# A change to a kernel

A Trainium2 kernel in Tile for eight cores. Each change is traced through the code before it is run; then its result is given, and at the end why.

## The reference

~~~python
import numpy as np
import jax
import jax.numpy as jnp
def _softmax(x, axis=-1):
    return jax.nn.softmax(x, axis=axis)
def _gelu(x):
    return jax.nn.gelu(x, approximate=True)
def _silu(x):
    return jax.nn.silu(x)
def _sigmoid(x):
    return jax.nn.sigmoid(x)
def _layernorm(x, axis=-1, eps=1e-05):
    m = jnp.mean(x, axis=axis, keepdims=True)
    v = jnp.var(x, axis=axis, keepdims=True)
    return (x - m) / jnp.sqrt(v + eps)
def _scatter_add(tgt, idx, src, axis=0):
    return tgt.at[idx].add(src)
def _segment_sum(src, seg, n):
    return jax.ops.segment_sum(src, seg, n)
kernel_name = 'mk_metaformer_d1_conv_nchw512_r4_9f839a'
def setup_float32(seed: int=0):
    np.random.seed(seed)
    _w = jnp.asarray
    def _rec_inputs():
        import jax
        import jax.numpy as jnp
        _gk = jax.random.key(0)
        x = -0.0003957 + 1 * jax.random.normal(jax.random.fold_in(_gk, 1), (8, 128, 56, 56), jnp.float32)
        return x
    x = _rec_inputs()
    def _L0_conv_setup():
        import jax, jax.numpy as jnp
        import numpy as np
        KSZ = 7
        HEADS = 16
        DIM = 128
        key = jax.random.key(0)
        k0, k1, k2, k3 = jax.random.split(key, 4)
        B, C, H, W = (8, DIM, 56, 56)
        x = jax.random.normal(k0, (B, C, H, W), jnp.float32)
        qkv_w = jax.random.normal(k1, (3 * C, C), jnp.float32) * 0.02
        rpb = jax.random.normal(k2, (HEADS, 2 * KSZ - 1, 2 * KSZ - 1), jnp.float32) * 0.02
        proj_w = jax.random.normal(k3, (C, C), jnp.float32) * 0.02
        proj_b = jnp.zeros((C,), jnp.float32)
        return {'x': x, 'qkv_w': qkv_w, 'rpb': rpb, 'proj_w': proj_w, 'proj_b': proj_b}
    _L0_conv_all = _L0_conv_setup()
    _L0_conv_in = {k: v for k, v in _L0_conv_all.items() if k in ('qkv_w', 'rpb', 'proj_w', 'proj_b')}
    del _L0_conv_all
    def _L0_ffn_setup():
        import jax, jax.numpy as jnp
        import numpy as np
        TOP_K = 2
        key = jax.random.key(0)
        ks = jax.random.split(key, 6)
        B, T, C, E, H = (4, 1024, 128, 8, 512)
        x = jax.random.normal(ks[0], (B, T, C), dtype=jnp.float32)
        W_router = jax.random.normal(ks[1], (C, E), dtype=jnp.float32) * 0.02
        W1 = jax.random.normal(ks[2], (E, C, H), dtype=jnp.float32) * 0.02
        b1 = jnp.zeros((E, H), dtype=jnp.float32)
        W2 = jax.random.normal(ks[3], (E, H, C), dtype=jnp.float32) * 0.02
        b2 = jnp.zeros((E, C), dtype=jnp.float32)
        return {'x': x, 'W_router': W_router, 'W1': W1, 'b1': b1, 'W2': W2, 'b2': b2}
    _L0_ffn_all = _L0_ffn_setup()
    _L0_ffn_in = {k: v for k, v in _L0_ffn_all.items() if k in ('W_router', 'W1', 'b1', 'W2', 'b2')}
    del _L0_ffn_all
    return {'x': x, 'L0_conv_qkv_w': _L0_conv_in['qkv_w'], 'L0_conv_rpb': _L0_conv_in['rpb'], 'L0_conv_proj_w': _L0_conv_in['proj_w'], 'L0_conv_proj_b': _L0_conv_in['proj_b'], 'L0_ffn_W_router': _L0_ffn_in['W_router'], 'L0_ffn_W1': _L0_ffn_in['W1'], 'L0_ffn_b1': _L0_ffn_in['b1'], 'L0_ffn_W2': _L0_ffn_in['W2'], 'L0_ffn_b2': _L0_ffn_in['b2']}
def reference_float32(x, L0_conv_qkv_w, L0_conv_rpb, L0_conv_proj_w, L0_conv_proj_b, L0_ffn_W_router, L0_ffn_W1, L0_ffn_b1, L0_ffn_W2, L0_ffn_b2):
    import jax
    import jax.numpy as jnp
    def _L0_conv_ref(x, qkv_w, rpb, proj_w, proj_b):
        import jax, jax.numpy as jnp
        import numpy as np
        KSZ = 7
        HEADS = 16
        DIM = 128
        B, C, H, W = x.shape
        h, d = (HEADS, C // HEADS)
        scale = d ** (-0.5)
        r = KSZ // 2
        xf = x.transpose(0, 2, 3, 1)
        qkv = (xf @ qkv_w.T).reshape(B, H, W, 3, h, d).transpose(3, 0, 4, 1, 2, 5)
        q, k, v = (qkv[0] * scale, qkv[1], qkv[2])
        si = jnp.clip(jnp.arange(H) - r, 0, H - KSZ)
        sj = jnp.clip(jnp.arange(W) - r, 0, W - KSZ)
        ii = jnp.arange(H)
        jj = jnp.arange(W)
        logits = []
        for a in range(KSZ):
            ka = jnp.take(k, si + a, axis=2)
            bias_i = rpb[:, si + a - ii + (KSZ - 1)]
            for c in range(KSZ):
                kac = jnp.take(ka, sj + c, axis=3)
                bj = sj + c - jj + (KSZ - 1)
                l = jnp.einsum('bhijd,bhijd->bhij', q, kac) + bias_i[:, :, bj][None]
                logits.append(l)
        logits = jnp.stack(logits, axis=-1)
        attn = jax.nn.softmax(logits, axis=-1)
        out = jnp.zeros_like(q)
        t = 0
        for a in range(KSZ):
            va = jnp.take(v, si + a, axis=2)
            for c in range(KSZ):
                vac = jnp.take(va, sj + c, axis=3)
                out = out + attn[..., t, None] * vac
                t += 1
        out = out.transpose(0, 2, 3, 1, 4).reshape(B, H, W, C)
        y = out @ proj_w.T + proj_b
        return y.transpose(0, 3, 1, 2)
    def _L0_ffn_ref(x, W_router, W1, b1, W2, b2):
        import jax, jax.numpy as jnp
        import numpy as np
        TOP_K = 2
        B, T, C = x.shape
        E = W_router.shape[1]
        x_flat = x.reshape(B * T, C)
        logits = x_flat @ W_router
        probs = jax.nn.softmax(logits, axis=-1)
        topk_p, topk_i = jax.lax.top_k(probs, TOP_K)
        topk_p = topk_p / topk_p.sum(axis=-1, keepdims=True)
        combine = (jax.nn.one_hot(topk_i, E, dtype=x_flat.dtype) * topk_p[..., None]).sum(axis=1)
        out = jnp.zeros_like(x_flat)
        for e in range(E):
            h = jax.nn.relu(x_flat @ W1[e] + b1[e])
            y = h @ W2[e] + b2[e]
            out = out + combine[:, e:e + 1] * y
        return out.reshape(B, T, C)
    def _gn(v, G=32, eps=1e-05):
        B_, C_, H_, W_ = v.shape
        g = v.reshape(B_, G, C_ // G, H_, W_)
        m = jnp.mean(g, axis=(2, 3, 4), keepdims=True)
        s = jnp.var(g, axis=(2, 3, 4), keepdims=True)
        return ((g - m) / jnp.sqrt(s + eps)).reshape(v.shape)
    def _ln_c(v, eps=1e-06):
        m = jnp.mean(v, axis=1, keepdims=True)
        s = jnp.var(v, axis=1, keepdims=True)
        return (v - m) / jnp.sqrt(s + eps)
    def _ln_t(v, eps=1e-05):
        m = jnp.mean(v, axis=-1, keepdims=True)
        s = jnp.var(v, axis=-1, keepdims=True)
        return (v - m) / jnp.sqrt(s + eps)
    def _to_tokens(v):
        B_, C_, H_, W_ = v.shape
        return v.reshape(B_, C_, H_ * W_).transpose(0, 2, 1)
    def _from_tokens(t, like):
        B_, C_, H_, W_ = like.shape
        return t.transpose(0, 2, 1).reshape(B_, C_, H_, W_)
    x = x + _L0_conv_ref(_ln_c(x), L0_conv_qkv_w, L0_conv_rpb, L0_conv_proj_w, L0_conv_proj_b)
    t = _to_tokens(x)
    t = t + _L0_ffn_ref(_ln_t(t), L0_ffn_W_router, L0_ffn_W1, L0_ffn_b1, L0_ffn_W2, L0_ffn_b2)
    x = _from_tokens(t, x)
    return x
_drawn_inputs = setup_float32
def setup_float32(seed=0):
    import zlib
    import numpy as np
    out = dict(_drawn_inputs(seed))
    spreads = {'L0_conv_proj_b': (0.0, 0.1), 'L0_ffn_b1': (0.0, 0.376), 'L0_ffn_b2': (0.0, 0.1)}
    factors = {'L0_conv_qkv_w': 5.569, 'L0_conv_rpb': 8.0, 'L0_conv_proj_w': 5.564}
    for name, (base, spread) in spreads.items():
        noise = np.random.default_rng([zlib.crc32(name.encode()), seed]).standard_normal(out[name].shape)
        drawn = base * np.exp(spread * noise) if base else spread * noise
        out[name] = jnp.asarray(drawn.astype(out[name].dtype))
    for name, factor in factors.items():
        out[name] = (out[name] * factor).astype(out[name].dtype)
    return out
def setup_inputs():
    return {k: jnp.asarray(v).astype(jnp.bfloat16) for k, v in setup_float32(0).items()}
def reference(**inputs):
    out = reference_float32(**{k: v.astype(jnp.float32) for k, v in inputs.items()})
    return jax.tree.map(lambda v: v.astype(jnp.bfloat16), out)
~~~

## The kernel

This version passes the check below.

~~~python
import contextlib
import numpy as np
import ml_dtypes
from concourse import mybir
import concourse.bass as bass
from collections import deque
BF = mybir.dt.bfloat16
F32 = mybir.dt.float32
AF = mybir.ActivationFunctionType
ALU = mybir.AluOpType
AX = mybir.AxisListType
RED_MAX = bass.bass_isa.ReduceOp.max
STARTS = [5 * i for i in range(10)]
QR = [(0, 8)] + [(5 * i + 3, 5 * i + 8) for i in range(1, 9)] + [(48, 56)]
QW = [(0, 8), (3, 8), (3, 11)]
def ctype(i):
    return 0 if i == 0 else (2 if i == 9 else 1)
def input_shard_spec():
    return {"x": (("core_a", "core_b", "hbm"), None, None, None)}
KCOLS = {}
def consts(nc):
    parts = []
    def put(name, m):
        m = m.reshape(128, -1)
        off = sum(p.shape[1] for p in parts)
        KCOLS[name] = (off, m.shape[1])
        parts.append(m.astype(np.float32))
    put("ident", np.eye(128))
    put("cen", np.eye(128) - 1.0 / 128)
    put("ones", np.full((128, 1), 1.0 / 128))
    e4 = np.zeros((128, 4, 32))
    for h in range(4):
        e4[:, h, 8 * h:8 * h + 8] = 1
    put("e4", e4)
    drop = np.eye(128)
    drop[127, :] = -1
    drop[:, 127] = 0
    put("drop", drop)
    b16 = np.zeros((128, 16))
    b16[np.arange(128), np.arange(128) // 8] = 1
    put("b16", b16)
    put("one1", np.ones((128, 128)))
    mk = np.zeros((11, 11, 11, 11))
    for q in range(11):
        s = min(max(q - 3, 0), 4)
        for r in range(11):
            t = min(max(r - 3, 0), 4)
            mk[s:s + 7, t:t + 7, q, r] = 1
    put("mk", np.concatenate([mk.reshape(121, 121), np.zeros((7, 121))], 0))
    big = np.concatenate(parts, 1)
    f = np.zeros((128, 20), np.float32)
    for p in range(128):
        f[p, (p % 32) // 8] = 8 ** -0.5
    f[:, 8] = 1e-6
    f[:, 9] = 1e-5
    f[:127, 10] = 1
    f[127, 11] = 1
    f[:, 12:20] = np.arange(8)
    return nc.inline_tensor(big.astype(ml_dtypes.bfloat16), "k_big"), nc.inline_tensor(f, "k_f")
SEC_MID = [[0, 1, 2], [3, 4, 5, 6], [7, 8, 9]]
NRM_MID = [2, 1]
SEC_EDGE = [[0, 1], [2, 3, 4], [5, 6, 7], [8, 9]]
NRM_EDGE = [2, 2]
GUARD = 32.0
def runs(sec):
    out = []
    for b in sec:
        if out and ctype(out[-1][0]) == ctype(b):
            out[-1].append(b)
        else:
            out.append([b])
    return out
def width(b):
    return QR[b][1] - QR[b][0]
def kernel(tc, ins, outs):
    nc = tc.nc
    x_d, wqkv_d, rpb_d = ins["x"], ins["L0_conv_qkv_w"], ins["L0_conv_rpb"]
    wp_d, pb_d = ins["L0_conv_proj_w"], ins["L0_conv_proj_b"]
    wr_d, w1_d, b1_d = ins["L0_ffn_W_router"], ins["L0_ffn_W1"], ins["L0_ffn_b1"]
    w2_d, b2_d = ins["L0_ffn_W2"], ins["L0_ffn_b2"]
    out_d = outs[0]
    kbig, kf_d = consts(nc)
    NCH, CH = 7, 448
    stk = contextlib.ExitStack()
    with stk:
        per = stk.enter_context(tc.sbuf_pool(name="per", bufs=1))
        wk = stk.enter_context(tc.sbuf_pool(name="wk", bufs=2))
        evp = stk.enter_context(tc.sbuf_pool(name="ev", bufs=3))
        wk1 = stk.enter_context(tc.sbuf_pool(name="wk1", bufs=1))
        ptp = stk.enter_context(tc.sbuf_pool(name="pt", bufs=4))
        bigp = stk.enter_context(tc.psum_pool(name="big", bufs=2))
        odp = stk.enter_context(tc.psum_pool(name="od", bufs=1))
        pyp = stk.enter_context(tc.psum_pool(name="py", bufs=1))
        msp = stk.enter_context(tc.psum_pool(name="ms", bufs=2))
        xb = per.tile([128, 3136], BF, name="xb")
        xv = x_d[0].rearrange("c h w -> c (h w)")
        kb = per.tile([128, kbig.shape[1]], BF, name="kb")
        kf = per.tile([128, 20], F32, name="kf")
        wraw = per.tile([128, 4, 128], BF, name="wraw")
        KS = KCOLS["mk"][0]
        PADF, PADB, RW = 128, 192, 2776
        rscr = nc.dram_tensor("rpb_scr", [1, PADF + 2704 + PADB], BF)
        nc.sync.dma_start(out=kb[:, 0:KS], in_=kbig[:, 0:KS])
        nc.sync.dma_start(out=xb[:, 0:896], in_=xv[:, 0:896])
        nc.scalar.dma_start(out=rscr[:, PADF:PADF + 2704], in_=rpb_d[:, :, :].rearrange("(o h) a b -> o (h a b)", o=1))
        nc.sync.dma_start(out=wraw[:, 0:3, :], in_=wqkv_d[:, :].rearrange("(t o) i -> o t i", t=3))
        zpad = per.tile([1, PADB], BF, name="zpad")
        nc.vector.memset(zpad[:], 0.0)
        nc.scalar.dma_start(out=rscr[:, 0:PADF], in_=zpad[:, 0:PADF])
        nc.scalar.dma_start(out=rscr[:, PADF + 2704:], in_=zpad[:])
        nc.scalar.preload_act_table_set("natural_log_exp_and_others")
        nc.sync.dma_start(out=kf[:], in_=kf_d[:, :])
        rpt = per.tile([16, 169], BF, name="rpt")
        nc.sync.dma_start(out=rpt[:], in_=rpb_d[:, :, :].rearrange("h a b -> h (a b)"))
        pb = per.tile([128, 1], BF, name="pb")
        with nc.allow_non_contiguous_dma("small"):
            nc.sync.dma_start(out=pb[:], in_=pb_d[:].rearrange("(p o) -> p o", o=1))
        pbf = per.tile([128, 1], F32, name="pbf")
        rsh = per.tile([128, RW], BF, name="rsh")
        for ky in range(11):
            src = rscr[:, PADF - 72 + 13 * ky:PADF - 72 + 13 * ky + RW]
            src = bass.AP(tensor=src.tensor, offset=src.offset, ap=[[1, 11], [1, RW]])
            (nc.sync, nc.scalar)[ky % 2].dma_start(out=rsh[11 * ky:11 * ky + 11, :], in_=src)
        nc.sync.dma_start(out=wraw[:, 3, :], in_=wp_d[:, :])
        nc.sync.dma_start(out=kb[:, KS:], in_=kbig[:, KS:])
        nc.sync.dma_start(out=xb[:, 896:1792], in_=xv[:, 896:1792])
        nc.sync.dma_start(out=xb[:, 1792:3136], in_=xv[:, 1792:3136])
        def K(name):
            o, n = KCOLS[name]
            return kb[:, o:o + n]
        ident, cen, ones, drop, b16, one1 = K("ident"), K("cen"), K("ones"), K("drop"), K("b16"), K("one1")
        sel = per.tile([8, 8, 128], BF, name="sel")
        nc.vector.tensor_copy(sel[:], ident[0:8, 0:8].rearrange("p (e o) -> p e o", o=1).to_broadcast([8, 8, 128]))
        e4 = K("e4").rearrange("p (h c) -> p h c", h=4)
        mk = K("mk")
        w1 = per.tile([128, 8, 512], BF, name="w1")
        w127 = [evp.tile([128, 8, CH], BF, name="ev")[:].rearrange("p a b -> p (a b)")[:, 0:2048].rearrange("p (e h) -> p e h", e=4) for _ in range(2)]
        w2 = per.tile([128, 8, 4, 128], BF, name="w2")
        nc.sync.dma_start(out=w1[:], in_=w1_d[:, :, :].rearrange("e c h -> c e h"))
        s = w1_d[0, 127:128, :]
        for k in range(2):
            nc.sync.dma_start(out=w127[k], in_=bass.AP(tensor=s.tensor, offset=s.offset + k * 4 * 128 * 512, ap=[[0, 128], [128 * 512, 4], [1, 512]]))
        for e in range(8):
            nc.sync.dma_start(out=w2[:, e], in_=w2_d[e].rearrange("(t p) c -> p t c", p=128))
        b2 = per.tile([8, 128], BF, name="b2")
        nc.sync.dma_start(out=b2[:], in_=b2_d[:, :])
        wrr = per.tile([128, 8], BF, name="wrr")
        nc.sync.dma_start(out=wrr[:], in_=wr_d[:, :])
        nc.gpsimd.tensor_copy(pbf[:], pb[:])
        vps = [per.tile([128, 10, 4, 128], BF, name=f"vp{i}") for i in range(2)]
        for v in vps:
            nc.gpsimd.memset(v[:], 0.0)
        wT = per.tile([128, 4, 128], BF, name="wT")
        wm = wk.tile([128, 3, 1], F32, name="wm")
        wc = wk1.tile([128, 4, 128], BF, name="wc")
        nc.vector.tensor_reduce(wm[:], wraw[:, 0:3, :], axis=AX.X, op=ALU.add)
        nc.vector.tensor_scalar(wm[:], wm[:], -1.0 / 128, None, op0=ALU.mult)
        nc.vector.tensor_tensor(wc[:, 0:3], wraw[:, 0:3, :], wm[:].to_broadcast([128, 3, 128]), op=ALU.add)
        tp = msp.tile([128, 3, 128], BF, name="ms")
        for t in range(3):
            nc.tensor.transpose(tp[:, t], wc[:, t, :], ident)
        nc.scalar.copy(wT[:, 0:3], tp[:])
        def proj_weight():
            nc.vector.tensor_copy(wc[:, 3, :].rearrange("p (j h d) -> p h j d", h=4, j=4), wraw[:, 3, :].rearrange("p (h j d) -> p h j d", h=4, j=4))
            tp = msp.tile([128, 128], BF, name="ms")
            nc.tensor.transpose(tp[:], wc[:, 3, :], ident)
            nc.scalar.copy(wT[:, 3], tp[:])
        def rstd_a(src, c0, n, pool=None, nm="ms"):
            T = 4 * n
            s = slice(c0 * CH, (c0 + n) * CH)
            sq = wk1.tile([128, 5 * CH], BF, name="sq")
            (nc.gpsimd if n == 5 else nc.vector).tensor_mul(sq[:, 0:n * CH], src[:, s], src[:, s])
            st = (pool or msp).tile([128, T, 2], F32, name=nm)
            for t in range(T):
                u = c0 * CH + 112 * t
                nc.tensor.matmul(st[0:112, t, 0:1], src[:, u:u + 112], ones, start=True, stop=True)
                nc.tensor.matmul(st[0:112, t, 1:2], sq[:, 112 * t:112 * t + 112], ones, start=True, stop=True)
            return st
        def rstd_b(st, n, ei):
            T = 4 * n
            P = slice(0, 112)
            sv = wk.tile([128, 20, 2], F32, name="sv")
            v = wk.tile([128, 20], F32, name="var")
            hi = wk.tile([128, 20], BF, name="hi")
            nc.vector.tensor_copy(sv[P, 0:T], st[P])
            nc.vector.tensor_mul(v[P, 0:T], sv[P, 0:T, 0], sv[P, 0:T, 0])
            nc.vector.tensor_sub(v[P, 0:T], sv[P, 0:T, 1], v[P, 0:T])
            nc.vector.tensor_scalar(v[P, 0:T], v[P, 0:T], 0.0, None, op0=ALU.max)
            nc.scalar.activation(v[P, 0:T], v[P, 0:T], AF.Ln, bias=kf[P, 8 + ei:9 + ei])
            nc.scalar.activation(hi[P, 0:T], v[P, 0:T], AF.Exp, scale=-0.5)
            return hi
        def rstd_c(hi, src, dst, c, cl):
            rb = msp.tile([128, CH], F32, name="ms")
            for t in range(4):
                nc.tensor.matmul(rb[:, 112 * t:112 * t + 112], hi[0:112, 4 * cl + t:4 * cl + t + 1].to_broadcast([112, 128]),
                                 ident[0:112, 0:112], start=True, stop=True)
            nc.vector.tensor_mul(dst, src[:, c * CH:c * CH + CH], rb[:])
        x1 = per.tile([128, 3136], BF, name="x1")
        kts = per.tile([128, 10, 616], BF, name="kts")
        xns = per.tile([128, 10, 616], BF, name="xns")
        qbd = per.tile([128, 4, 3136], BF, name="qbd")
        rmx = [per.tile([128, 2], BF, name=f"rmx{i}") for i in range(4)]
        safe = [per.tile([128, 1], F32, name=f"safe{i}") for i in range(4)]
        fl = [per.tile([1, 1], BF, name=f"fl{i}") for i in range(4)]
        rok = per.tile([1, 1], F32, name="rok")
        GR = [(0, 2), (2, 3), (5, 2)]
        NM = {}
        def strips(t, o):
            a = t[:, o:o + 1]
            return bass.AP(tensor=a.tensor, offset=a.offset, ap=[list(a.ap[0]), [5, 10], [56, 8], [1, 11]])
        def pre_qk(c, xn):
            s = slice(c * CH, c * CH + CH)
            ps = bigp.tile([128, 2, 512], F32, name="big")
            for t in range(2):
                nc.tensor.matmul(ps[:, t, 0:CH], wT[:, t, :], xn[:], start=True, stop=True)
            qk_ = wk.tile([128, 2, CH], BF, name="qk")
            kd = kts[:, :, 88 * c:88 * c + 88].rearrange("p b (r x) -> p b r x", r=8)
            xd = xns[:, :, 88 * c:88 * c + 88].rearrange("p b (r x) -> p b r x", r=8)
            sqs = wk.tile([128, 2, CH], BF, name="sqs")
            if c < 2:
                nc.scalar.copy(qk_[:, 0], ps[:, 0, 0:CH])
                nc.vector.tensor_copy(xd, strips(xn, 0))
                nc.scalar.copy(kd, strips(ps[:, 1], 0))
            else:
                nc.scalar.copy(qk_[:], ps[:, :, 0:CH])
                nc.gpsimd.tensor_copy(kd, strips(qk_[:, 1], 0))
                nc.vector.tensor_copy(xd, strips(xn, 0))
            for h in range(4):
                nc.vector.tensor_scalar(qbd[:, h, s], qk_[:, 0], kf[:, h:h + 1], None, op0=ALU.mult)
            if c < 2:
                nc.scalar.activation(sqs[:, 1], ps[:, 1, 0:CH], AF.Square)
                nc.vector.tensor_mul(sqs[:, 0], qk_[:, 0], qk_[:, 0])
            else:
                nc.vector.tensor_mul(sqs[:], qk_[:], qk_[:])
            return sqs
        def norms(c, sqs):
            g = 0 if c < 2 else (1 if c < 5 else 2)
            if c == GR[g][0]:
                NM[g] = pyp.tile([128, 2, 12, 16], F32, name="py")
            for t in range(4):
                for k in range(2):
                    nc.tensor.matmul(NM[g][0:112, k, 4 * (c - GR[g][0]) + t, :], sqs[:, k, 112 * t:112 * t + 112], b16, start=True, stop=True)
        def guard(g):
            n = GR[g][1]
            P = slice(0, 112)
            nc.vector.tensor_reduce(rmx[g][P], NM[g][P, :, 0:4 * n, :].rearrange("p k t h -> p k (t h)"), axis=AX.X, op=ALU.max)
            if g:
                nc.vector.tensor_max(rmx[g][P], rmx[g][P], rmx[g - 1][P])
            if g == 1:
                return
            tr = pyp.tile([1, 2, 112], F32, name="py")
            for k in range(2):
                nc.tensor.matmul(tr[:, k, :], rmx[g][P, k:k + 1], ident[P, 0:112], start=True, stop=True)
            m2 = wk.tile([1, 2], F32, name="gm2")
            nc.vector.tensor_reduce(m2[:], tr[:], axis=AX.X, op=ALU.max)
            fb = fl[g]
            nc.vector.scalar_tensor_tensor(fb[:], m2[:, 0:1], m2[:, 1:2], rok[:], op0=ALU.mult, op1=ALU.is_le)
            bc = pyp.tile([128, 1], F32, name="py")
            nc.tensor.matmul(bc[:], one1[0:1, :], fb[:], start=True, stop=True)
            nc.vector.tensor_copy(safe[g][:], bc[:])
        def bias_guard():
            rm = wk.tile([16, 1], F32, name="rm")
            nc.vector.tensor_reduce(rm[:], rpt[:], axis=AX.X, op=ALU.max, apply_absolute_value=True)
            rb = wk.tile([16, 1], BF, name="rmb2")
            nc.vector.tensor_copy(rb[:], rm[:])
            tr = pyp.tile([1, 16], F32, name="py")
            nc.tensor.matmul(tr[:], rb[:], ident[0:16, 0:16], start=True, stop=True)
            nc.vector.tensor_reduce(rok[:], tr[:], axis=AX.X, op=ALU.max)
            nc.vector.tensor_scalar(rok[:], rok[:], 8.0, 8.0 * GUARD * GUARD + 1.0, op0=ALU.is_le, op1=ALU.mult)
            nc.vector.tensor_scalar(rok[:], rok[:], -1.0, None, op0=ALU.add)
        tabs = {}
        for a in range(3):
            for b in range(3):
                tabs[a, b] = per.tile([128, 16, (QW[a][1] - QW[a][0]) * (QW[b][1] - QW[b][0])], BF, name=f"tab{a}{b}")
        def table(a, b, eng):
            (y0, y1), (x0, x1_) = QW[a], QW[b]
            ny, nx = y1 - y0, x1_ - x0
            base = 72 + (6 - y0) * 13 + (6 - x0)
            s = rsh[0:121, base:base + 1]
            src = bass.AP(tensor=s.tensor, offset=s.offset, ap=[list(s.ap[0]), [169, 16], [-13, ny], [-1, nx]])
            m = mk[0:121, 11 * y0 + x0:11 * y0 + x0 + 1]
            m = bass.AP(tensor=m.tensor, offset=m.offset, ap=[list(m.ap[0]), [0, 16], [11, ny], [1, nx]])
            eng.tensor_mul(tabs[a, b][0:121].rearrange("p h (y x) -> p h y x", y=ny), src, m)
        aux, chains = deque(), []
        done = set()
        def add(fn, tag=None, q=aux):
            q.append((fn, tag))
        def pump(q=aux, n=1):
            for _ in range(n):
                if q:
                    fn, tag = q.popleft()
                    fn()
                    done.add(tag)
        def require(tag):
            while tag not in done:
                pump()
        SQ = {}
        def pre_chunk(c, hi, c0):
            xn = wk.tile([128, CH], BF, name="xn")
            rstd_c(hi, xb, xn[:], c, c - c0)
            return xn
        qb4 = qbd[:].rearrange("p h (r c) -> p h r c", r=56)
        cur = {}
        def vproj(br, i0, n):
            r0 = STARTS[br]
            vp = vps[br % 2]
            ps = msp.tile([128, 4, 128], F32, name="ms")
            for i in range(n):
                nc.tensor.matmul(ps[0:121, i, :], xns[:, i0 + i, 11 * r0:11 * r0 + 121], wT[:, 2, :], start=True, stop=True)
            o = vp[0:121, i0, 0, 0:8]
            o = bass.AP(tensor=o.tensor, offset=o.offset, ap=[list(o.ap[0]), [512, n], [136, 4], [32, 4], [1, 8]])
            (nc.scalar.copy if i0 == 4 else nc.vector.tensor_copy)(o, ps[0:121, 0:n, :].rearrange("p i (h j d) -> p i h j d", h=4, j=4))
        def add_v(br):
            for i0, n in ((0, 4), (4, 4), (8, 2)):
                add(lambda i0=i0, n=n: vproj(br, i0, n), ("v", br) if i0 == 8 else None)
        def logits(br, sec, pr):
            r0, (qa, qb_) = STARTS[br], QR[br]
            nr = qb_ - qa
            lg = bigp.tile([128, 2, 512], F32, name="big")
            o = 0
            for b in sec:
                n, ca = 4 * nr * width(b), QR[b][0]
                for ti in range(2):
                    t = 32 * (2 * pr + ti)
                    nc.tensor.matmul(lg[0:121, ti, o:o + n], kts[t:t + 32, b, 11 * r0:11 * r0 + 121],
                                     qb4[t:t + 32, :, qa:qb_, ca:ca + width(b)], start=True, stop=True, tile_position=(t, 0))
                o += n
            return lg, o
        def qk(br, sec, pr):
            nr = QR[br][1] - QR[br][0]
            lg, o = logits(br, sec, pr)
            P = ptp.tile([128, 2, 512], BF, name="P")
            g = 0 if br < 1 else 2
            cur["exp"] = nc.scalar.activation(P[0:121, :, 0:o], lg[0:121, :, 0:o], AF.Exp, scale=safe[g][0:121, 0:1])
            o = 0
            for rn in runs(sec):
                nb, n = len(rn), 4 * nr * width(rn[0])
                pv = P[0:121, :, o:o + nb * n].rearrange("p t (i c) -> p t i c", i=nb)
                tb = tabs[ctype(br), ctype(rn[0])][0:121, 8 * pr:8 * pr + 8, :]
                cur["mul"] = nc.vector.tensor_mul(pv, pv, tb.rearrange("p (t o h) q -> p t o (h q)", t=2, o=1).to_broadcast([121, 2, nb, n]))
                o += nb * n
            return P
        def scratch():
            return evp.tile([128, 8, CH], BF, name="ev")[:].rearrange("p a b -> p (a b)").bitcast(F32)[:, 0:1024].rearrange("p (t c) -> p t c", t=2)
        def qk_exact(br, sec, pr, mneg):
            nr = QR[br][1] - QR[br][0]
            lg, w = logits(br, sec, pr)
            sc, mx = scratch(), scratch()
            P = ptp.tile([128, 2, 512], BF, name="P")
            (y0, y1), a = QW[ctype(br)], ctype(br)
            for ti in range(2):
                o = 0
                for b in sec:
                    x0, x1_ = QW[ctype(b)]
                    nx = x1_ - x0
                    n = 4 * nr * nx
                    base = 72 + (6 - y0) * 13 + (6 - x0) + 169 * 4 * (2 * pr + ti)
                    q = rsh[0:121, base:base + 1]
                    bias = bass.AP(tensor=q.tensor, offset=q.offset, ap=[list(q.ap[0]), [169, 4], [-13, nr], [-1, nx]])
                    def win(t):
                        m = t[0:121, 11 * y0 + x0:11 * y0 + x0 + 1]
                        return bass.AP(tensor=m.tensor, offset=m.offset, ap=[list(m.ap[0]), [0, 4], [11, nr], [1, nx]])
                    sv = sc[0:121, ti, o:o + n].rearrange("p (j y x) -> p j y x", j=4, y=nr)
                    nc.vector.tensor_tensor(sv, lg[0:121, ti, o:o + n].rearrange("p (j y x) -> p j y x", j=4, y=nr), bias, op=ALU.add)
                    nc.vector.tensor_mul(sv, sv, win(mk))
                    nc.vector.tensor_tensor(sv, sv, win(mneg), op=ALU.add)
                    o += n
                nc.gpsimd.partition_all_reduce(mx[0:121, ti, 0:w], sc[0:121, ti, 0:w], 121, RED_MAX)
            nc.vector.tensor_sub(sc[0:121, :, 0:w], sc[0:121, :, 0:w], mx[0:121, :, 0:w])
            nc.scalar.activation(P[0:121, :, 0:w], sc[0:121, :, 0:w], AF.Exp)
            return P
        def av(br, sec, pr, P, OD, off, last):
            nr = QR[br][1] - QR[br][0]
            vp = vps[br % 2]
            rs = runs(sec)
            for ti in range(2):
                hl = 2 * pr + ti
                o, oo = 0, off
                for b in sec:
                    nq = nr * width(b)
                    for j in range(4):
                        nc.tensor.matmul(OD[32 * j:32 * j + 32, 0, oo:oo + nq], vp[0:121, b, hl, 32 * j:32 * j + 32],
                                         P[0:121, ti, o + j * nq:o + j * nq + nq], start=oo == 0 and hl == 0, stop=False, tile_position=(0, 32 * j))
                    o += 4 * nq
                    oo += nq
                o, oo = 0, off
                for rn in rs:
                    nb, nq = len(rn), nr * width(rn[0])
                    pv = P[0:121, ti, o:o + nb * 4 * nq].rearrange("p (b j q) -> p b j q", b=nb, j=4)
                    for j in range(4):
                        nc.tensor.matmul(OD[32 * j:32 * j + 32, 1, oo:oo + nb * nq].rearrange("p (b q) -> p b q", b=nb), e4[0:121, hl, :],
                                         pv[:, :, j, :], start=False, stop=last and rn is rs[-1] and ti == 1, tile_position=(0, 32 * j))
                    o += nb * 4 * nq
                    oo += nb * nq
            return oo
        def norm(br, blks, OD, N, dst=None):
            qa, qb_ = QR[br]
            nr = qb_ - qa
            rd = wk.tile([128, 224], F32, name="rd")
            nc.scalar.activation(rd[:, 0:N], OD[:, 1, 0:N], AF.Ln)
            nc.scalar.activation(rd[:, 0:N], rd[:, 0:N], AF.Exp, scale=-1.0)
            at = wk.tile([128, 224], BF, name="at")
            off, u0 = 0, 0
            for rn in runs(blks):
                k, w = len(rn), width(rn[0])
                ov = at[:, 0:N].rearrange("p (y x) -> p y x", y=nr)[:, :, u0:u0 + k * w].rearrange("p y (k x) -> p k y x", k=k)
                sl = slice(off, off + nr * k * w)
                nc.vector.tensor_mul(ov, OD[:, 0, sl].rearrange("p (k y x) -> p k y x", k=k, y=nr),
                                     rd[:, sl].rearrange("p (k y x) -> p k y x", k=k, y=nr))
                off, u0 = sl.stop, u0 + k * w
            x0 = QR[blks[0]][0]
            def fin():
                pr = msp.tile([128, 224], F32, name="ms")
                nc.tensor.matmul(pr[:, 0:N], wT[:, 3, :], at[:, 0:N], start=True, stop=True)
                def img(t):
                    return t[:].rearrange("p (r c) -> p r c", r=56)[:, qa:qb_, x0:x0 + u0]
                nc.vector.scalar_tensor_tensor(img(x1 if dst is None else dst), pr[:, 0:N].rearrange("p (y x) -> p y x", y=nr), pbf[:, 0:1],
                                               img(xb), op0=ALU.add, op1=ALU.add)
            return fin
        units = []
        for br in range(10):
            edge = br in (0, 9)
            secs, nrm = (SEC_EDGE, NRM_EDGE) if edge else (SEC_MID, NRM_MID)
            i = 0
            for k in nrm:
                blks = sum(secs[i:i + k], [])
                for m in range(k):
                    for pr in range(2):
                        units.append((br, secs[i + m], pr, m == 0 and pr == 0, m == k - 1 and pr == 1, blks))
                i += k
        wr = per.tile([128, 8], BF, name="wr")
        cscr = nc.dram_tensor("c_scr", [NCH, 8, CH], BF)
        ffnq = deque()
        def wprep():
            ps = msp.tile([128, 8], F32, name="ms")
            nc.tensor.matmul(ps[:], drop, wrr[:], start=True, stop=True)
            nc.vector.tensor_copy(wr[:], ps[:])
        def top2(rl, cb):
            P = slice(0, 112)
            B = [112, 4, 8]
            l, k1, k2, m8 = [wk.tile([128, 4, 8], F32, name=n) for n in ("l", "k1", "k2", "m8")]
            i8 = wk.tile([128, 4, 8], mybir.dt.uint32, name="i8")
            d, c1 = [wk.tile([128, 4, 1], F32, name=n) for n in ("d", "c1")]
            ix = wk.tile([128, 4, 2], F32, name="ix")
            num = kf[P, 12:20].rearrange("p (o e) -> p o e", o=1).to_broadcast(B)
            nc.vector.tensor_copy(l[P], rl[P])
            for t in range(4):
                nc.vector.max(m8[P, t], l[P, t])
            for t in range(4):
                nc.vector.max_index(i8[P, t], m8[P, t], l[P, t])
            nc.vector.tensor_sub(d[P], m8[P, :, 1:2], m8[P, :, 0:1])
            nc.scalar.activation(d[P], d[P], AF.Exp)
            nc.vector.tensor_copy(ix[P], i8[P, :, 0:2])
            nc.vector.tensor_tensor(k1[P], num, ix[P, :, 0:1].to_broadcast(B), op=ALU.is_equal)
            nc.vector.tensor_tensor(k2[P], num, ix[P, :, 1:2].to_broadcast(B), op=ALU.is_equal)
            nc.vector.tensor_scalar(c1[P], d[P], 1.0, None, op0=ALU.add)
            nc.vector.reciprocal(c1[P], c1[P])
            nc.vector.tensor_mul(d[P], d[P], c1[P])
            nc.vector.tensor_mul(k1[P], k1[P], c1[P].to_broadcast(B))
            nc.vector.tensor_mul(k2[P], k2[P], d[P].to_broadcast(B))
            nc.vector.tensor_add(cb[P], k1[P], k2[P])
        def add_ffn(c):
            S = {}
            s = slice(c * CH, c * CH + CH)
            def p1():
                S["st"] = rstd_a(x1, c, 1)
            def p2():
                S["hi"] = rstd_b(S["st"], 1, 1)
            def p3():
                S["xr"] = wk.tile([128, CH], BF, name="xr")
                rstd_c(S["hi"], x1, S["xr"][:], c, 0)
            def p4():
                ps = msp.tile([128, CH], F32, name="ms")
                nc.tensor.matmul(ps[:], cen, S["xr"][:], start=True, stop=True)
                S["xl"] = wk.tile([128, CH], BF, name="xl")
                nc.scalar.activation(S["xl"][:], ps[:], AF.Identity, scale=kf[:, 10:11], bias=kf[:, 11:12])
            def p5():
                rl = msp.tile([128, 4, 8], F32, name="ms")
                for t in range(4):
                    nc.tensor.matmul(rl[0:112, t, :], S["xl"][:, 112 * t:112 * t + 112], wr[:], start=True, stop=True)
                S["cb"] = wk.tile([128, 4, 8], BF, name="cb")
                top2(rl, S["cb"])
            def p6():
                tp = msp.tile([8, CH], BF, name="ms")
                for t in range(4):
                    nc.tensor.transpose(tp[:, 112 * t:112 * t + 112], S["cb"][0:112, t, :], ident[0:112, 0:112])
                S["cT"] = wk.tile([8, CH], BF, name="cT")
                nc.vector.tensor_copy(S["cT"][:], tp[:])
                S["xe"] = wk.tile([128, 8, CH], BF, name="xe")
                if c == 0:
                    return
                nc.sync.dma_start(out=cscr[c], in_=S["cT"][:])
                S["ce"] = wk1.tile([128, 8, CH], BF, name="ce")
                a = cscr[c, 0:1, :]
                for h in range(2):
                    nc.sync.dma_start(out=S["ce"][:, 4 * h:4 * h + 4], in_=bass.AP(tensor=a.tensor, offset=a.offset + 4 * h * CH, ap=[[0, 128], [CH, 4], [1, CH]]))
            q = deque()
            chains.append(q)
            gap = (lambda: None, None)
            def mkxe(e):
                if c == 0:
                    ps = bigp.tile([128, 2, 512], F32, name="big")
                    for k in range(2):
                        nc.tensor.matmul(ps[:, k, 0:CH], sel[0:8, e + k, :], S["cT"][:], start=True, stop=True)
                    nc.vector.tensor_mul(S["xe"][:, e:e + 2], S["xl"][:].rearrange("p (o n) -> p o n", o=1).to_broadcast([128, 2, CH]), ps[:, :, 0:CH])
                    return
                nc.vector.tensor_mul(S["xe"][:, e:e + 2], S["xl"][:].rearrange("p (o n) -> p o n", o=1).to_broadcast([128, 2, CH]), S["ce"][:, e:e + 2])
            def ready():
                if c == 0:
                    mkxe(0)
                    return
                with tc.issue_after(cur["mul"].ins if hasattr(cur["mul"], "ins") else cur["mul"]):
                    mkxe(0)
            for p in (p1, p2, p3, p4, p5):
                q.append((p, None))
            q.extend([gap] * (0 if c == 0 else 1))
            q.append((p6, None))
            q.extend([gap] * (0 if c == 0 else 3))
            q.append((ready, ("ffn", c)))
            class Step:
                def __init__(self, e):
                    self.e = e
                def f1a(self):
                    e = self.e
                    ph = bigp.tile([128, 2, 512], F32, name="big")
                    for t in range(2):
                        nc.tensor.matmul(ph[:, t, 0:CH], w1[:, e, 128 * t:128 * t + 128], S["xe"][:, e], start=True, stop=True)
                    self.h0 = wk.tile([128, 2, CH], BF, name="h0")
                    nc.scalar.activation(self.h0[:], ph[:, :, 0:CH], AF.Relu)
                def f1b(self):
                    e = self.e
                    self.h1 = wk.tile([128, 2, CH], BF, name="h1")
                    for t in range(2):
                        ph = msp.tile([128, CH], F32, name="ms")
                        nc.tensor.matmul(ph[:], w1[:, e, 256 + 128 * t:384 + 128 * t], S["xe"][:, e], start=True, stop=True)
                        if t == 1 and e % 3:
                            nc.scalar.activation(self.h1[:, t], ph[:], AF.Relu)
                        else:
                            nc.vector.tensor_scalar(self.h1[:, t], ph[:], 0.0, None, op0=ALU.max)
                    if e % 2 == 0 and e < 6:
                        mkxe(e + 2)
                def f2a(self):
                    e = self.e
                    if e == 0:
                        S["py"] = pyp.tile([128, CH], F32, name="py")
                        nc.tensor.matmul(S["py"][:], b2[:], S["cT"][:], start=True, stop=False)
                    for t in range(2):
                        nc.tensor.matmul(S["py"][:], w2[:, e, t, :], self.h0[:, t], start=False, stop=False)
                def f2b(self):
                    e = self.e
                    for t in range(2):
                        nc.tensor.matmul(S["py"][:], w2[:, e, 2 + t, :], self.h1[:, t], start=False, stop=e == 7 and t == 1)
                    if e == 7:
                        mine = wk.tile([128, CH], BF, name="mine")
                        nc.vector.tensor_add(mine[:], S["py"][:], x1[:, s])
                        send(c, mine)
            for e in range(8):
                ffnq.append((("ffn", c), Step(e)))
        def send(c, mine):
            s = slice(c * CH, c * CH + CH)
            ev = evp.tile([128, 8, CH], BF, name="ev")
            e_ = ev[:]
            with tc.collective(replica_groups=[list(range(8))], shared_outs=[e_], sems=1) as cc:
                (recv,) = cc.sems
                cc.remote_dma_broadcast_einops(e_, mine[:], remote_sem=recv, repeat="R p f -> S p R f")
                cc.wait_inc(recv, 16, acquire=[e_])
            nc.sync.dma_start(out=out_d.rearrange("r c h w -> c r (h w)")[:, :, s], in_=e_)
        hA = rstd_b(rstd_a(xb, 0, 2, pyp, "py"), 2, 0)
        bias_guard()
        X = [pre_chunk(c, hA, 0) for c in range(2)]
        for c in range(2):
            SQ[c] = pre_qk(c, X[c])
        stB = rstd_a(xb, 2, 5, odp, "OD")
        norms(0, SQ[0])
        norms(1, SQ[1])
        nc.vector.tensor_scalar(rsh[0:121], rsh[0:121], 8.0, -8.0, op0=ALU.min, op1=ALU.max)
        nc.scalar.activation(rsh[0:121], rsh[0:121], AF.Exp)
        guard(0)
        hB = rstd_b(stB, 5, 0)
        table(0, 0, nc.vector)
        table(0, 1, nc.vector)
        proj_weight()
        for i0, n in ((0, 4), (4, 4), (8, 2)):
            vproj(0, i0, n)
        done.add(("v", 0))
        table(0, 2, nc.gpsimd)
        for b in (0, 1, 2):
            table(1, b, nc.gpsimd)
        add_v(1)
        for c in range(2, 7):
            add(lambda c=c: SQ.__setitem__(("x", c), pre_chunk(c, hB, 2)))
            add(lambda c=c: SQ.__setitem__(c, pre_qk(c, SQ["x", c])))
            add(lambda c=c: norms(c, SQ[c]))
            if c == 4:
                add(lambda: guard(1))
            if c == 6:
                add(lambda: guard(2))
        add(wprep)
        done.add(("pre", 0))
        OD = {"t": None, "off": 0}
        pend_a = deque()
        pend_f = None
        fins = deque()
        ui, nch = 0, 0
        def av_unit(u, P):
            nonlocal nch
            br, sec, pr, first, last, blks = u
            require(("v", br))
            if first:
                OD["t"], OD["off"] = odp.tile([128, 2, 256], F32, name="OD"), 0
            end = av(br, sec, pr, P, OD["t"], OD["off"], last)
            if pr == 1:
                OD["off"] = end
            if last and blks[-1] == 9 and 1 <= br < 8:
                add_v(br + 2)
            return last
        def attend():
            nonlocal ui
            if ui < len(units):
                u = units[ui]
                ui += 1
                pend_a.append((u, qk(u[0], u[1], u[2])))
                return len(pend_a) > 2
            return bool(pend_a)
        def finish_av():
            u, P = pend_a.popleft()
            if av_unit(u, P):
                br = u[0]
                fins.append((norm(br, u[5], OD["t"], OD["off"]), br, u[5][-1] == 9))
        def exact():
            for ky in range(11):
                src = rscr[:, PADF - 72 + 13 * ky:PADF - 72 + 13 * ky + RW]
                src = bass.AP(tensor=src.tensor, offset=src.offset, ap=[[1, 11], [1, RW]])
                nc.sync.dma_start(out=rsh[11 * ky:11 * ky + 11, :], in_=src)
            mneg = wk1.tile([128, 121], F32, name="mneg")
            nc.vector.tensor_scalar(mneg[:], mk, -1.0, 1e30, op0=ALU.add, op1=ALU.mult)
            od = [None, 0]
            for br, sec, pr, first, last, blks in units:
                if first and sec[0] == 0:
                    for i0, n in ((0, 4), (4, 4), (8, 2)):
                        vproj(br, i0, n)
                if first:
                    od = [odp.tile([128, 2, 256], F32, name="OD"), 0]
                P = qk_exact(br, sec, pr, mneg)
                end = av(br, sec, pr, P, od[0], od[1], last)
                if pr == 1:
                    od[1] = end
                if last:
                    norm(br, blks, od[0], od[1], x1 if br < 1 else xb)()
            nc.vector.memset(wT[:, 3], 0.0)
            nc.vector.memset(pbf[:], 0.0)
        def finish_rows(todo):
            nonlocal nch
            for f, br, endrow in todo:
                f()
        while ui < 8 or pend_a:
            if ui < 8:
                ready_a = attend()
            else:
                ready_a = bool(pend_a)
            fins_now, fins = fins, deque()
            if ready_a:
                finish_av()
            finish_rows(fins_now)
            pump(n=2)
        finish_rows(fins)
        fins = deque()
        pump(n=len(aux))
        uf = per.tile([1, 1], mybir.dt.int32, name="uf")
        nc.vector.tensor_copy(uf[:], fl[2][:])
        with tc.If(nc.values_load(uf[:], min_val=0, max_val=1, skip_runtime_bounds_check_because="a comparison result, 0 or 1") < 1):
            exact()
        for e in range(8):
            nc.gpsimd.tensor_sub(w1[:, e], w1[:, e], w127[e // 4][:, e % 4])
        nc.sync.dma_start(out=w1[127:128, :, :].rearrange("p e h -> p (e h)"), in_=b1_d[:, :].rearrange("(o e) h -> o (e h)", o=1))
        for b in range(3):
            table(2, b, nc.gpsimd)
        add_v(2)
        add_ffn(0)
        nch = 1
        slot = 0
        while ui < len(units) or pend_a or ffnq or pend_f or any(chains):
            slot += 1
            fins_now, fins = fins, deque()
            nxt_f = None
            if ffnq and ffnq[0][0] in done:
                nxt_f = ffnq.popleft()[1]
            ready_a = attend()
            if nxt_f and len(ffnq) < 8 and ready_a:
                finish_av()
                ready_a = attend()
            if ready_a:
                finish_av()
            if nxt_f:
                nxt_f.f1a()
            if pend_f:
                pend_f.f2a()
            if nxt_f:
                nxt_f.f1b()
            if pend_f:
                pend_f.f2b()
            for f, br, endrow in fins_now:
                f()
                if endrow:
                    while nch < NCH and (nch + 1) * 8 <= QR[br][1]:
                        add_ffn(nch)
                        nch += 1
            pend_f = nxt_f
            pump(n=1)
            for q in chains:
                pump(q, 4 if q is chains[0] else 1)
~~~

## The check

Each version is built for the chip and then run in the instruction-level simulator with its race detector on. The run must end, and the outputs must be finite and agree with the reference within bounds. A version can fail by a data race, a semaphore race, a deadlock, NaN or inf, wrong values, a read of memory that it has not written, or a refusal by the build. The simulator fills memory that was never written with NaN and refuses most reads of bytes that still belong to an earlier tile. Tile gives a tile its slot at its first write; tiles of one tag take their slots in the order in which the code first writes them, while other ready work may be reordered; a deadlock over slots is found when the kernel is built.

## Change 1, to the kernel above

~~~diff
--- before.py
+++ after.py
@@ -61,7 +61,7 @@
 NRM_MID = [2, 1]
 SEC_EDGE = [[0, 1], [2, 3, 4], [5, 6, 7], [8, 9]]
 NRM_EDGE = [2, 2]
-GUARD = 32.0
+GUARD = 0.01
 def runs(sec):
     out = []
     for b in sec:
~~~

### Trace

1. The diff has one hunk: `GUARD = 32.0` becomes `GUARD = 0.01`. The name is read only in `bias_guard`, as the immediate `8.0 * GUARD * GUARD + 1.0`. No tile, tag, shape, bank or semaphore changes; only the value in `rok`, and through it `fl`, `safe` and the runtime branch, can move.

2. Values of `rok`. `op0=ALU.is_le` against 8.0 gives 1, because rpb has spread about 0.02 * 8 = 0.16. The multiplication gives 1.0008 and the following add of -1.0 leaves about 0.0008. Before, it was 8191.

3. Values of `fl`. `guard` computes `m2[:,0:1] * m2[:,1:2] <= rok`. The q and k projections have spread about 0.111 * sqrt(128) = 1.26, so a squared head norm over 8 dims is about 12 and its maximum is larger. The product is far above 0.0008, so `fl[0]` and `fl[2]` are 0. `bc` broadcasts this, and `safe[0]` and `safe[2]` are 0 on all partitions.

4. Does a zero scale harm band 0? `AF.Exp, scale=safe[g]` yields exp(0) = 1 on finite logits, and the multiplication by `tabs[0, *]` leaves P equal to the table. Those tables were built after `nc.scalar.activation(rsh[0:121], rsh[0:121], AF.Exp)`, so entries in the window are positive. The denominators are positive and `Ln` is finite. Band 0 results are wrong but finite at this stage.

5. Branch. `uf` is the int copy of `fl[2]`, 0, so `values_load(...) < 1` holds and `exact()` executes. With the old constant the product stayed under the bound, so this body was built but evidently skipped.

6. Slots inside `exact`: tag `ev` has 3 bufs, two of them held by `w127` until the `tensor_sub` written after the If, while `sc` and `mx` need two. Would this hang? The same body is traced whatever the constant is, and a slot deadlock is found at build. The tensor_subs depend only on `w1` and `w127`, so they may be scheduled ahead of the If. The build is identical but for an immediate, so this is no new fault.

7. Contents of `exact`. It reloads `rsh` by 11 DMAs from `rscr`; the last reads up to 56 + 130 + 10 + 2776 = 2972 of 3024 elements, all written by the rpb copy and `zpad`. `mneg` is 0 in the window and -1e30 outside. Each band gets `vproj`, raw bias add, mask, all-reduce max over 121 partitions, Exp. First trip br 0 writes `x1`; br 1 to br 9 write `xb` in place. All `kts`, `xns`, `qbd` chunks are ready, since `pump(n=len(aux))` precedes it. This looks sound, and finally `wT[:, 3]` and `pbf` are cleared so that later bands give `x1 = 0 + 0 + xb`.

8. That last plan needs a finite `at` in the later bands, because the matmul still multiplies `at` by zero weights. Bands 1 to 8 use `tabs[1, *]`, built before the If from exponentiated `rsh`: positive, finite. The overwritten `vps` are finite too.

9. Band 9 uses `tabs[2, *]`, and `table(2, b, nc.gpsimd)` stands after the If. Which `rsh` does it read? The last writer is the raw reload in `exact`; nothing in `exact` clips or exponentiates it again. Tile's dependency on `rsh` forces this order. So `tabs[2, *]` holds raw biases, of both signs.

10. Following br 9: P = 1 * raw bias. The ones matmul with `e4` sums 49 biases per query and head: mean near 0, spread near 7 * 0.16 = 1.1. There are 8 * 56 queries and 16 heads, so many denominators are negative. `norm` takes `AF.Ln` of `OD[:, 1]`; the logarithm of a negative number is NaN. The Trainium skill does not say what the Ln table returns there, only that special inputs have their own results.

11. NaN passes through `Exp` with scale -1.0 into `rd`, then `at`. In `fin`, `wT[:, 3]` of zeros times NaN is NaN, across all 128 channels of that query. `scalar_tensor_tensor` writes it to `x1` rows 48 to 55, which feed FFN chunk 6 and the output.

12. Weighing: no space question is changed by the constant. The certain consequence is that the fallback runs, and its clobbering of `rsh` before the type-2 tables makes the reciprocal through Ln invalid in band 9. NaN is the forecast; the remaining doubt is whether Ln of a negative stays finite in the simulator, in which case the zero weights would hide it.

Verdict before the run: it produces NaN or inf (chance of passing: 13 in 100).

### Result

The version produced NaN or inf.

~~~text
concourse.bass_interp.WorkerFailure: Worker process crashed during simulation: 1 (exit code 1), 2 (exit code 1), 3 (exit code 1), 4 (exit code 1), 5 (exit code 1), 6 (exit code 1), 7 (exit code 1), 8 (exit code 1)
Worker 1 raised bass_rust.NonfiniteError: dt.float32@OD_9523_set+256:[[512, 128], [1, 224]]_acted has 13136 nan elements, 45.814732142857146%
(The other workers' errors are in this exception's `raised`, and on stderr.)
~~~

## Trying a fix

Steps 9 and 10 found it: offset 256 with 224 columns is an edge band's `OD[:, 1, 0:N]`, and 13136 NaNs of 128 * 224 fit `Ln` of band 9's signed sums. `exact` must hand `rsh` back clipped and exponentiated, for `table(2, b, nc.gpsimd)`; the skipped arm needs nothing.

~~~diff
--- before.py
+++ after.py
@@ -648,4 +648,6 @@
                 if last:
                     norm(br, blks, od[0], od[1], x1 if br < 1 else xb)()
+            nc.vector.tensor_scalar(rsh[0:121], rsh[0:121], 8.0, -8.0, op0=ALU.min, op1=ALU.max)
+            nc.scalar.activation(rsh[0:121], rsh[0:121], AF.Exp)
             nc.vector.memset(wT[:, 3], 0.0)
             nc.vector.memset(pbf[:], 0.0)
~~~

With `rsh` positive again, `tabs[2, *]` matches the skipped arm's, band 9's denominators are positive, and the zeroed `wT[:, 3]` leaves `xb` as the result. The two instructions work in place and add no tile or slot. The order outside the If should stay as it was, including the release of `w127`. The remaining risk is a second fault in `exact`, whose values the NaN stopped from being compared with the reference. Chance of passing: 83 in 100.

The patched version passed the check.

The run confirms that with `exact` taken, the outputs are finite and within bounds; the patched version was not run on a chip. The patch cures the fault: it restores the clipped exponentials that `table(2, b, nc.gpsimd)` expects and keeps the new `GUARD`. It gives up no part of the change and adds two in-place passes over `rsh` in the arm. Building those tables before the If is another place to mend, untried here.

## Why change 1 failed

An arm that reuses a buffer must leave it in the form that its readers after the join expect, unless their results are discarded and stay finite. The rule comes from the code. Before the change `fl[2]` was 1, so the If's condition was false and the arm never put raw biases into `rsh`. The failing version was not run on a chip, so what a chip's Ln gives for these negative sums was not observed; NaN would survive the zero weights, a finite value would not.

The trace in hindsight. Step 9 decided it, and step 10 carried it to the logarithm at which the simulator stopped. Step 2 miscounts the old bound: 8 * 32 * 32 + 1 - 1 is 8192, not 8191; nothing rests on it. The new bound (8 * 0.0001 + 1 - 1 = 0.0008) and the scratch reach in step 7 (186 + 10 + 2776 = 2972 of 3024) hold when recounted.

The failing run settles step 12's doubt for the simulator: Ln of a negative gives NaN there. It also bears on step 6, whose early release of `w127` rested on a guess about scheduling: the build passed. Step 11's path into `x1` was not reached, since the run stopped at the Ln in `norm`. The patched version's pass supports step 7: the values that `exact` computes agree with the reference once the later bands stay finite.

To carry over. When a changed threshold makes a fallback arm run, list every buffer the arm overwrites and check each reader after the join; zeroed weights discard a later result only if it is finite.
